# A change to a kernel

A Trainium2 kernel in raw Bass. Each change is traced through the code before it is run; then its result is given, and at the end why.

## The inputs

From the reference program:

~~~python
kernel_name = 'mk_xattn_ffn_d2_seqx_r8_39a107'
~~~

The reference program's inputs, by name, type and shape:

~~~text
x: float32 [64, 64, 256]
ctx_1024: float32 [64, 64, 128]
fside_BxSx2_0: float32 [64, 64, 2]
L0_xattn_Wq: float32 [256, 256]
L0_xattn_Wkv: float32 [128, 512]
L0_xattn_Wout: float32 [256, 256]
L0_xattn_bout: float32 [256]
L0_ffn_w_r: float32 [256]
L0_ffn_b_r: float32 []
L0_ffn_w1: float32 [256, 1024]
L0_ffn_b1: float32 [1024]
L0_ffn_w2: float32 [1024, 256]
L0_ffn_b2: float32 [256]
L1_xattn_Wq: float32 [256, 256]
L1_xattn_bq: float32 [256]
L1_xattn_Wk: float32 [128, 256]
L1_xattn_bk: float32 [256]
L1_xattn_Wv: float32 [128, 256]
L1_xattn_bv: float32 [256]
L1_xattn_Wkv_dca: float32 [128, 512]
L1_xattn_bkv_dca: float32 [512]
L1_xattn_qn_w: float32 [16]
L1_xattn_qn_b: float32 [16]
L1_xattn_kn_w: float32 [16]
L1_xattn_kn_b: float32 [16]
L1_xattn_kn_dca_w: float32 [16]
L1_xattn_kn_dca_b: float32 [16]
L1_xattn_Wo: float32 [256, 256]
L1_xattn_bo: float32 [256]
L1_ffn_gate_w: float32 [64, 256]
L1_ffn_wg: float32 [64, 256, 96]
L1_ffn_wu: float32 [64, 256, 96]
L1_ffn_wd: float32 [64, 96, 256]
~~~

## The kernel

This version passes the check below. Parts that the changes do not touch are left out, as marked.

~~~python
from contextlib import ExitStack
import numpy as np
import concourse.bass as bass
import concourse.mybir as mybir
F32 = mybir.dt.float32
U32 = mybir.dt.uint32
ALU = mybir.AluOpType
ACT = mybir.ActivationFunctionType
AX = mybir.AxisListType
P = 128
B, S, D = 64, 64, 256
C = 128
T = B * S
NT = T // P
KC = D // P
# ... lines 16 to 25 left out
FC = F // P
# ... lines 27 to 35 left out
E, TOPK, I, CAP = 64, 8, 96, 64
NP_E = E // 2
ROW = D + E
TAKEN = -3.0e38
NB_E = NP_E // 2
RING_E = 9
GOT_E = 6
GT = 4
# ... lines 44 to 103 left out
def first_attention(nc, ins, k, bank):
    with ExitStack() as stack:
# ... lines 106 to 137 left out
        b_turn, b_qk, b_pr, b_o, b_s = bank(0), bank(1), bank(2), bank(3), bank(4, 4)
        DEPTH = 5
        k.a_x1, k.a_raw1 = a_x1, a_raw1
        PARTS = len(x_in)
# ... lines 142 to 149 left out
        def sync(sp):
            def load_x(c):
                part = slice(c * NT // PARTS, (c + 1) * NT // PARTS)
# ... lines 153 to 359 left out
        def vector(dve):
            dve.wait_ge(a_const, 16 * len(consts))
            angles = ang[:, :].rearrange("p (m f) -> p m f", f=2)
            dve.tensor_tensor(angles, stretch(pos[:, :, :].rearrange("p t a -> p (t a)"), 2), spread(freq[:, :], 2 * NT),
                              ALU.mult).then_inc(a_angles, 1)
            dve.wait_ge(a_angles, 1)
            dve.tensor_scalar(whole[:, :], ang[:, :], 1.0 / TWO_PI, ROUND, ALU.mult, ALU.add).then_inc(a_angles, 1)
            dve.wait_ge(a_angles, 2)
            dve.tensor_scalar(whole[:, :], whole[:, :], ROUND, -TWO_PI, ALU.subtract, ALU.mult).then_inc(a_angles, 1)
            dve.wait_ge(a_angles, 3)
            dve.tensor_tensor(ang[:, :], ang[:, :], whole[:, :], ALU.add).then_inc(a_angles, 1)
            dve.wait_ge(a_angles, 4)
            dve.scalar_tensor_tensor(out=mirror[:, :], in0=ang[:, :], scalar=-1.0, in1=ang[:, :],
                                     op0=ALU.mult, op1=ALU.min).then_inc(a_angles, 1)
            dve.wait_ge(a_angles, 5)
            dve.tensor_scalar(mirror[:, :], mirror[:, :], float(np.pi / 2), None, ALU.add).then_inc(a_angles, 1)
# ... lines 376 to 383 left out
            def step(n, i, u, on):
                t, a, w, f = n, n - 2, n - 3, n - 4
                v = 1 - u
                if on[0]:
                    if later(t, 2):
                        dve.wait_ge(a_xnT, t - 1)
                    dve.tensor_scalar(xn[:, u, :], tile_of(k.xres, t), column_of(k.rstd, t), column_of(k.nmr, t),
                                      ALU.mult, ALU.add).then_inc(a_xn, 1)
# ... lines 392 to 400 left out
                if on[0]:
# ... lines 402 to 405 left out
                    for dst, src, table in ((part_a, heads, cos_t), (part_b, heads[:, :, :, ::-1], sin_t)):
                        here = table[:, t, :, :] if isinstance(t, int) else table[:, bass.ds(t, 1), :, :].rearrange("p a f e -> p (a f) e")
                        dve.tensor_tensor(dst[:, u, :].rearrange("p (h f e) -> p h f e", f=HD0 // 2, e=2), src,
                                          here.rearrange("p (a f) e -> p a f e", a=1).to_broadcast([P, 2 * H0, HD0 // 2, 2]),
                                          ALU.mult).then_inc(a_rope, 1)
                if on[4]:
                    dve.wait_ge(a_out, f + 1)
                    dve.wait_ge(a_bias, f + 1)
                    dve.tensor_tensor(tile_of(k.xres, f), b_turn[:, D:2 * D], tile_of(k.xres, f), ALU.add).then_inc(a_x1, 1)
# ... lines 415 to 421 left out
                if on[3]:
# ... lines 423 to 425 left out
                    dve.tensor_tensor(att[:, v, :].rearrange("p (n h d) -> p n h d", n=NHP0, h=2),
                                      o3[:, :, 0:2 * HD0].rearrange("p n (h d) -> p n h d", h=2),
                                      rcp[:, :].rearrange("p (n h a) -> p n h a", h=2, a=1).to_broadcast([P, NHP0, 2, HD0]),
                                      ALU.mult).then_inc(a_att, 1)
            return step
        return Stage(z.signals, sync=sync, gpsimd=gpsimd, tensor=tensor, scalar=scalar, vector=vector)
def kept_feed_forward(nc, ins, k, bank):
    with ExitStack() as stack:
# ... lines 434 to 452 left out
        hid = z.sb("f_hid", [P, 2, FC, P])
# ... lines 454 to 461 left out
        b_row, b_xs, b_pick, b_h, b_y, b_back = bank(4), bank(5), bank(6), [bank(7), bank(1)], bank(0), [bank(2), bank(3)]
        k.f_centred, k.f_raw, k.f_x2, k.f_xsTc, k.f_pickTc = f_centred, f_raw, f_x2, f_xsTc, f_pickTc
        def gpsimd(pool):
            pool.memset(pick[:, :, :, :], 0.0).then_inc(f_fill, 1)
            pool.wait_ge(k.loaded, 16 * len(k.later_loads))
            pool.tensor_tensor(k.vb_col[:, :], k.vb_cols[:, 0:KC], k.vb_cols[:, KC:2 * KC], ALU.add).then_inc(k.g_vbcol, 1)
# ... lines 468 to 470 left out
            while width:
# ... lines 472 to 474 left out
                pool.tensor_tensor(dst, src[:, :, 0:width], src[:, :, width:2 * width], ALU.add).then_inc(f_centre, 1)
# ... lines 476 to 478 left out
            pool.tensor_scalar(means, means, -1.0 / HD1, None, ALU.mult).then_inc(f_centre, 1)
            pool.wait_ge(f_centre, done + 1)
            pool.tensor_tensor(heads, heads, stretch(means, HD1), ALU.add).then_inc(f_centred, 1)
        def tensor(pe):
            pe.wait_ge(k.loaded, 16 * len(k.later_loads))
            def rank_rows(q, v):
# ... lines 485 to 487 left out
                for j in range(2):
                    mm = pe.transpose(b_row[:, j * P:(j + 1) * P], score[:, v, j:j + 1].to_broadcast([P, P]), k.ident[:, :])
                mm.then_inc(f_row, 1)
            def step(n, i, u, on, ranked=False):
# ... lines 492 to 495 left out
                def up(half):
                    if later(m, 1):
                        pe.wait_ge(f_gelu, FC * (m - 1) + 4 * half + 4)
                    for c in range(4 * half, 4 * half + 4):
                        for d in range(KC):
                            mm = pe.matmul(b_h[half][:, (c % 4) * P:(c % 4 + 1) * P], k.w1[:, d, c * P:(c + 1) * P],
                                           xs_t[:, u, d, :], start=(d == 0), stop=(d == KC - 1))
                    mm.then_inc(f_h, 1)
# ... lines 504 to 506 left out
                if on[3]:
# ... lines 508 to 510 left out
                    for j in range(2):
                        rows = slice(64 * j, 64 * j + 64)
                        mm = pe.matmul(b_back[j][:, 0:D], pick_t[rows, v, j, :], ys[rows, v, :], start=True, stop=True)
                        mm.then_inc(f_returned, 1)
                if on[2]:
                    up(1)
                if on[1]:
# ... lines 518 to 521 left out
                    for j in range(2):
                        for c in range(KC):
                            mm = pe.matmul(b_xs[:, c * P + j * 64:c * P + j * 64 + 64], xn[:, v, j, c * P:(c + 1) * P],
                                           pick[:, v, j, j * 64:j * 64 + 64], start=True, stop=True)
                    mm.then_inc(f_xsT, 1)
                    for j in range(2):
                        mm = pe.transpose(b_pick[:, j * P:(j + 1) * P], pick[:, v, j, :], k.ident[:, :])
                    mm.then_inc(f_pickT, 1)
                if on[2]:
# ... lines 531 to 534 left out
                    for c in range(FC):
                        if c % 4 == 0:
                            pe.wait_ge(f_gelu, FC * m + c + 4)
                        mm = pe.matmul(b_y[:, 0:D], hid[:, u, c, :], k.w2[:, c, :], start=(c == 0), stop=(c == FC - 1))
                    mm.then_inc(f_y, 1)
            return step, rank_rows
        def scalar(act):
            act.wait_ge(k.loaded, 16 * len(k.later_loads))
            def step(n, i, u, on):
                q, m = n - 1, n - 2
                v = 1 - u
                if on[2]:
                    if later(m, 2):
                        act.wait_ge(f_y, m - 1)
                    for c in range(FC):
                        if c % 4 == 0:
                            act.wait_ge(f_h, 2 * m + c // 4 + 1)
                        act.activation(hid[:, u, c, :], b_h[c // 4][:, (c % 4) * P:(c % 4 + 1) * P], ACT.Gelu_apprx_tanh,
                                       bias=k.b1[:, c:c + 1]).then_inc(f_gelu, 1)
                if on[1]:
                    act.wait_ge(f_xsT, q + 1)
                    if later(q, 2):
                        act.wait_ge(f_h, 2 * (q - 1))
                    act.activation(xs_t[:, v, :, :].rearrange("p c s -> p (c s)"), b_xs[:, 0:KC * P],
                                   ACT.Copy).then_inc(f_xsTc, 1)
                    act.wait_ge(f_pickT, q + 1)
                    if later(q, 2):
                        act.wait_ge(f_returned, 2 * (q - 1))
                    act.activation(pick_t[:, v, :, :].rearrange("p j s -> p (j s)"), b_pick[:, 0:2 * P],
                                   ACT.Copy).then_inc(f_pickTc, 1)
            return step
        def vector(dve):
            dve.wait_ge(f_fill, 1)
            dve.wait_ge(k.loaded, 16 * len(k.later_loads))
            def step(n, i, u, on):
                r, q, m, f = n, n - 1, n - 2, n - 3
                v = 1 - u
                if on[1]:
                    dve.wait_ge(f_row, q + 1)
                    for j in range(2):
# ... lines 575 to 578 left out
                        dve.scalar_tensor_tensor(out=junk2[:, j, :], in0=row, scalar=own, in1=k.same[:, :], op0=ALU.is_gt,
                                                 op1=ALU.mult, accum_out=above[:, v, j:j + 1]).then_inc(f_above_done, 1)
                        dve.wait_ge(f_above_done, t + 1)
                        dve.scalar_tensor_tensor(out=junk2[:, j, :], in0=row, scalar=own, in1=k.earlier[:, :], op0=ALU.is_equal,
                                                 op1=ALU.mult, accum_out=tied[:, v, j:j + 1]).then_inc(f_tied_done, 1)
                    if later(q, 2):
                        dve.wait_ge(f_pickT, q - 1)
                    for j in range(2):
                        t = 2 * q + j
                        dve.wait_ge(f_tied_done, t + 1)
                        dve.tensor_scalar(pick[:, v, j, j * 64:j * 64 + 64], k.slot[:, :], above[:, v, j:j + 1],
                                          tied[:, v, j:j + 1], ALU.subtract, ALU.is_equal).then_inc(f_pick_done, 1)
                if on[3]:
                    dve.wait_ge(f_returned, 2 * f + 2)
                    for j in range(2):
                        t = 2 * f + j
                        dve.tensor_tensor(tile_of(k.xres, t), b_back[j][:, 0:D], tile_of(k.xres, t), ALU.add).then_inc(f_x2, 1)
                if on[0]:
                    if later(r, 2):
                        dve.wait_ge(f_xsT, r - 1)
                    for j in range(2):
                        t = 2 * r + j
                        dve.tensor_scalar(xn[:, u, j, :], tile_of(k.xres, t), column_of(k.rstd, t), column_of(k.nmr, t),
                                          ALU.mult, ALU.add).then_inc(f_xn_done, 1)
# ... lines 603 to 615 left out
                if on[2]:
# ... lines 617 to 619 left out
                    dve.tensor_tensor(ys[:, u, :], b_y[:, 0:D], k.b2[:, :], ALU.add).then_inc(f_ys_done, 1)
            return step
        return Stage(z.signals, gpsimd=gpsimd, tensor=tensor, scalar=scalar, vector=vector)
def second_attention(nc, ins, k, bank):
    with ExitStack() as stack:
# ... lines 625 to 642 left out
        halves = z.sb("g_halves", [P, 2, NHP1, 4, HD1])
# ... lines 644 to 655 left out
        b_turn, b_qk, b_v, b_pr = bank(4), bank(5), bank(6), bank(7)
# ... lines 657 to 685 left out
        def gpsimd(pool):
# ... lines 687 to 692 left out
            for h in range(2):
                rows = slice(64 * h, 64 * h + 64)
                for kind in range(2):
                    w = 4 * HD1 + 2 * kind + h
                    for u in range(2):
                        ones = v_bd[rows, u, :, :, w:w + 1].rearrange("p b n a -> p (b n) a")
                        pool.tensor_scalar(ones, ones, k.kind[rows, kind:kind + 1], None, ALU.add).then_inc(g_fill, 1)
                pool.wait_ge(g_fill, 4 + 4 * (h + 1))
            pool.wait_ge(k.g_obias, 1)
            def step(n, i, u, on):
                t, tk, w = n, n - 1, n - 3
                v = 1 - u
                if on[0]:
                    pool.wait_ge(g_xn_s, t + 1)
                    pool.tensor_tensor(tile_of(k.xres, t), tile_of(k.xres, t), out_bias[:, :], ALU.add).then_inc(g_bias, 1)
                if on[1]:
# ... lines 709 to 711 left out
                    pool.tensor_tensor(
# ... lines 713 to 715 left out
                        ALU.mult).then_inc(g_kbd, 1)
                if on[3]:
# ... lines 718 to 720 left out
                    pool.tensor_tensor(att[:, v, :].rearrange("p (n w) -> p n w", n=NHP1),
                                       halves[:, v, :, 0:2, :].rearrange("p n w d -> p n (w d)"),
                                       halves[:, v, :, 2:4, :].rearrange("p n w d -> p n (w d)"), ALU.add).then_inc(g_att_s, 1)
# ... lines 724 to 829 left out
        def scalar(act):
# ... lines 831 to 836 left out
            def step(n, i, u, on, squared=False):
# ... lines 838 to 855 left out
                if on[0]:
# ... lines 857 to 859 left out
                    act.activation(xn_t[:, u, :, :].rearrange("p c q -> p (c q)"), b_turn[:, 0:D], ACT.Copy).then_inc(g_xnTc, 1)
                if on[3]:
                    exps(1)
                if on[4]:
# ... lines 864 to 866 left out
                    act.activation(att_t[:, u, :, :].rearrange("p c q -> p (c q)"), b_turn[:, 0:D], ACT.Copy).then_inc(g_attTc, 1)
# ... lines 868 to 879 left out
                if on[2]:
# ... lines 881 to 883 left out
                    for h in range(2):
                        rows = slice(64 * h, 64 * h + 64)
                        act.activation(v_bd[rows, u, :, :, 0:4 * HD1].rearrange("p b n (e f d) -> p f e (b n) d", e=2, f=2)[:, h],
                                       b_v[rows, :].rearrange("p (e m d) -> p e m d", e=2, d=HD1), ACT.Copy).then_inc(g_vc, 1)
            return step, square
        def vector(dve):
            dve.wait_ge(k.f_centred, 1)
            def head(n, i, u, on):
                t, tk = n, n - 1
                v = 1 - u
                if on[0]:
                    if later(t, 2):
                        dve.wait_ge(g_xnT, t - 1)
                    dve.tensor_scalar(xn[:, u, :], tile_of(k.xres, t), column_of(k.rstd, t), column_of(k.nmr, t),
                                      ALU.mult, ALU.add).then_inc(g_xn_s, 1)
                if on[1]:
                    dve.wait_ge(g_sq_s, tk + 1)
                    dve.tensor_reduce(var[:, v, :], sq[:, v, :].rearrange("p (h d) -> p h d", d=HD1), AX.X, ALU.add).then_inc(g_var_s, 1)
            def rest(n, i, u, on):
# ... lines 903 to 910 left out
                if on[1]:
# ... lines 912 to 914 left out
                    dve.tensor_tensor(hat[:, v, :].rearrange("p (h d) -> p h d", d=HD1), qk[:, v, :].rearrange("p (h d) -> p h d", d=HD1),
                                      stretch(hrstd[:, v, :], HD1), ALU.mult).then_inc(g_hat_s, 1)
                if on[2]:
                    if later(a, 2):
                        dve.wait_ge(g_prT, 2 * a - 2)
                    for kind, cols, count in kinds:
                        dve.wait_ge(g_top_s, 2 * a + kind + 1)
                        dve.tensor_tensor(su[:, :, cols], sc[:, :, cols], stretch(top[:, kind, :], count), ALU.subtract).then_inc(g_sub_s, 1)
                if on[4]:
                    dve.wait_ge(g_out, f + 1)
                    dve.wait_ge(g_bias, f + 1)
                    dve.tensor_tensor(tile_of(k.xres, f), b_turn[:, D:2 * D], tile_of(k.xres, f), ALU.add).then_inc(g_x3, 1)
# ... lines 927 to 933 left out
                if on[3]:
# ... lines 935 to 937 left out
                    dve.tensor_tensor(halves[:, v, :, :, :],
                                      o3[:, :, 0:4 * HD1].rearrange("p n (w d) -> p n w d", d=HD1),
                                      rcp[:, :, :].rearrange("p n (w a) -> p n w a", a=1).to_broadcast([P, NHP1, 4, HD1]),
                                      ALU.mult).then_inc(g_div, 1)
                if on[0]:
# ... lines 943 to 945 left out
                    dve.tensor_tensor(qk[:, u, :], b_qk[:, :], k.wcen[:, 4 * D:6 * D], ALU.add).then_inc(g_qk_s, 1)
# ... lines 947 to 951 left out
def route(nc, ins, k, bank, table):
    with ExitStack() as stack:
        z = Scope(nc, stack)
        row = z.sb("r_row", [P, NT // GT, GT, ROW])
        xn_t = z.sb("r_xn_t", [P, 2, GT, KC, P])
        best = z.sb("r_best", [P, 2, GT, TOPK])
        neg = z.sb("r_neg", [P, 2, GT])
        marked = z.sb("r_marked", [P, 2, GT, E])
        ex = z.sb("r_ex", [P, 2, GT, E])
        chosen = z.sb("r_chosen", [P, 2, GT, E])
        total, share = z.sb("r_total", [P, 2, GT]), z.sb("r_share", [P, 2, GT])
        vals = z.sb("r_vals", [P, 2, GT, E])
# ... lines 964 to 968 left out
        b_turn, b_log, b_vals = [bank(0), bank(1)], [bank(5), bank(6)], [bank(2), bank(3)]
        k.r_found = r_found
        groups = NT // GT
# ... lines 972 to 976 left out
        def sync(sp):
            sp.wait_ge(k.g_x3, NT)
            for g in range(groups):
                sp.wait_ge(r_xn, GT * (g + 1))
                sp.wait_ge(r_w, g + 1)
                for h in range(2):
                    sp.dma_start(rows_of(table, g, h), row[:, g, h::2, :]).then_inc(k.rows_set, 16)
                load_experts(sp, ins, k, g)
        def gpsimd(pool):
            for g in range(groups):
# ... lines 987 to 989 left out
                pool.tensor_tensor(row[:, g, :, D:ROW], chosen[:, v, :, :], stretch(share[:, v, :], E),
                                   ALU.mult).then_inc(r_w, 1)
        def tensor(pe):
            def step(n):
                g = n
                if g < groups:
                    if not g:
                        pe.wait_ge(k.g_sub_s, 2 * NT)
                    for j in range(GT):
                        pe.wait_ge(r_xn, GT * g + j + 1)
                        if j % 2 == 0 and g:
                            pe.wait_ge(r_xnTc, 2 * (g - 1) + j // 2 + 1)
                        for c in range(KC):
                            m = pe.transpose(b_turn[j // 2][:, ((j % 2) * KC + c) * P:((j % 2) * KC + c + 1) * P],
                                             row[:, g, j, c * P:(c + 1) * P], k.ident[:, :])
# ... lines 1005 to 1007 left out
                if 0 <= g < groups:
                    v = g % 2
                    pe.wait_ge(r_xnTc, 2 * g + 2)
                    if g >= 2:
                        pe.wait_ge(r_marked_s, GT * (g - 1))
                        pe.wait_ge(r_ex_s, GT * (g - 1))
                    for j in range(GT):
# ... lines 1015 to 1019 left out
                if 0 <= g < groups:
# ... lines 1021 to 1024 left out
                    for p in range(GT // 2):
                        m = pe.transpose(b_vals[v][:, p * P:(p + 1) * P],
                                         vals[:, v, 2 * p:2 * p + 2, :].rearrange("p j e -> p (j e)"), k.ident[:, :])
                    m.then_inc(r_valsT, 1)
            return step
        def scalar(act):
            def normalise(g):
                act.wait_ge(k.shifted, 1 + (EARLY_R_SUMS if tile_in(g, GT - 1) < EARLY_R else LATE_R_SUMS))
                for j in range(GT):
                    t = tile_in(g, j)
                    act.activation(row[:, g, j, 0:D], tile_of(k.xres, t), ACT.Identity, bias=column_of(k.nmr, t),
                                   scale=column_of(k.rstd, t)).then_inc(r_xn, 1)
            def step(n):
                g = n
                if g < groups:
                    for h in range(2):
                        act.wait_ge(r_xnT, 2 * g + h + 1)
                        act.activation(xn_t[:, g % 2, 2 * h:2 * h + 2, :, :].rearrange("p j c q -> p (j c q)"),
                                       b_turn[h][:, :], ACT.Copy).then_inc(r_xnTc, 1)
                if n + 1 < groups:
                    normalise(n + 1)
                g = n - 1
                if 0 <= g < groups:
                    v = g % 2
                    act.wait_ge(r_neg_s, g + 1)
                    act.wait_ge(r_log, g + 1)
                    act.wait_ge(r_marked_s, GT * (g + 1))
                    if g >= 2:
                        act.wait_ge(r_chosen_s, g - 1)
                    for j in range(GT):
                        act.activation(ex[:, v, j, :], b_log[v][:, j * E:(j + 1) * E], ACT.Exp,
                                       bias=neg[:, v, j:j + 1]).then_inc(r_ex_s, 1)
                g = n - 3
                if 0 <= g < groups:
                    act.wait_ge(r_valsT, g + 1)
                    act.activation(k.found[:, g * 2 * P:(g + 1) * 2 * P], b_vals[g % 2][:, 0:2 * P], ACT.Copy).then_inc(r_found, 1)
            return step, normalise
        def vector(dve):
            def step(n):
                g = n - 1
                if 0 <= g < groups:
                    v = g % 2
                    dve.wait_ge(r_log, g + 1)
                    for j in range(GT):
                        dve.max(best[:, v, j, :], b_log[v][:, j * E:(j + 1) * E]).then_inc(r_best_s, 1)
                    dve.wait_ge(r_best_s, GT * (g + 1))
                    if g >= 2:
                        dve.wait_ge(r_ex_s, GT * (g - 1))
                    dve.tensor_scalar(neg[:, v, :], best[:, v, :, 0], -1.0, None, ALU.mult).then_inc(r_neg_s, 1)
                    for j in range(GT):
                        dve.match_replace(marked[:, v, j, :], best[:, v, j, :], b_log[v][:, j * E:(j + 1) * E],
                                          TAKEN).then_inc(r_marked_s, 1)
                g = n - 2
                if 0 <= g < groups:
                    v = g % 2
                    dve.wait_ge(r_marked_s, GT * (g + 1))
                    if g >= 2:
                        dve.wait_ge(r_valsT, g - 1)
                        dve.wait_ge(r_w, g - 1)
                    dve.scalar_tensor_tensor(out=vals[:, v, :, :], in0=marked[:, v, :, :], scalar=TAKEN,
                                             in1=stretch(k.countdown[:, GT * g:GT * g + GT], E),
                                             op0=ALU.is_equal, op1=ALU.mult).then_inc(r_vals_s, 1)
                    dve.wait_ge(r_ex_s, GT * (g + 1))
                    dve.scalar_tensor_tensor(out=chosen[:, v, :, :], in0=marked[:, v, :, :], scalar=TAKEN,
                                             in1=ex[:, v, :, :], op0=ALU.is_equal, op1=ALU.mult).then_inc(r_chosen_s, 1)
                    dve.wait_ge(r_chosen_s, g + 1)
                    dve.tensor_reduce(total[:, v, :], chosen[:, v, :, :], AX.X, ALU.add).then_inc(r_total_s, 1)
                    dve.wait_ge(r_total_s, g + 1)
                    dve.reciprocal(share[:, v, :], total[:, v, :]).then_inc(r_share_s, 1)
            return step
        return Stage(z.signals, sync=sync, gpsimd=gpsimd, tensor=tensor, scalar=scalar, vector=vector)
def load_experts(sp, ins, k, n):
    wide, down = 4 * KC * 2 * I, 4 * D
    sp.dma_start(k.w_gu[:, n % RING_E, :, :, :].rearrange("p e c i -> p (e c i)"),
                 ins["experts_in"][:, n * wide:(n + 1) * wide]).then_inc(k.w_in[n % RING_E], 16)
    sp.dma_start(k.w_d[:, n % RING_E, :, :].rearrange("i e d -> i (e d)"),
                 ins["experts_out"][:, n * down:(n + 1) * down]).then_inc(k.w_in[n % RING_E], 16)
def fill_slots(nc, ins, k, bank, stack):
# ... lines 1103 to 1123 left out
    def sync(sp):
        for n in range(NT // GT, RING_E):
            load_experts(sp, ins, k, n)
    def vector(dve):
        dve.wait_ge(k.r_found, NT // GT)
        first_of(dve, k.found[:, :], best, s_max, s_rep)
        dve.wait_ge(s_backc, 1)
        first_of(dve, both[:, :], first[:, 0, :], s_max2, s_rep2)
        dve.wait_ge(s_max2, rounds)
        dve.tensor_copy(first[:, 1, :], first[:, 0, :]).then_inc(s_dup, 1)
        dve.wait_ge(s_last, 1)
        for h in range(2):
            rows = slice(64 * h, 64 * h + 64)
            dve.tensor_copy(value[rows, :], bank(2)[rows, 0:E].rearrange("p (j e) -> p j e", e=2)[:, :, h]).then_inc(s_value_s, 1)
        dve.wait_ge(s_value_s, 2)
        dve.scalar_tensor_tensor(out=empty[:, :], in0=value[:, :], scalar=0.0, in1=k.row_number[:, :],
                                 op0=ALU.is_equal, op1=ALU.mult).then_inc(s_empty_s, 1)
        dve.tensor_scalar(name[:, :], value[:, :], -1.0, float(T), ALU.mult, ALU.add).then_inc(s_name_s, 1)
        dve.wait_ge(s_empty_s, 1)
        dve.wait_ge(s_name_s, 1)
        dve.tensor_tensor(k.token[:, :], empty[:, :], name[:, :], ALU.add).then_inc(s_token, 1)
        dve.wait_ge(s_token, 1)
        dve.scalar_tensor_tensor(out=k.move[:, :], in0=k.token[:, :], scalar=-1.0, in1=k.spare_row[:, :],
                                 op0=ALU.mult, op1=ALU.add).then_inc(s_move, 1)
        dve.wait_ge(s_move, 1)
    def tensor(pe):
        pe.wait_ge(s_max, rounds)
        pe.transpose(bank(0)[0:CAP, 0:P], best[:, :], k.ident[:, :]).then_inc(s_turn, 1)
        pe.wait_ge(s_turnc, 1)
        for h in range(2):
            m = pe.transpose(bank(1)[0:E, h * CAP:(h + 1) * CAP], best_t[:, h * E:(h + 1) * E], k.ident[0:CAP, 0:CAP])
        m.then_inc(s_back, 1)
        pe.wait_ge(s_dup, 1)
        pe.transpose(bank(2)[:, 0:E], first[:, :, :].rearrange("e a c -> e (a c)"), k.ident[0:E, 0:E]).then_inc(s_last, 1)
    def scalar(act):
        act.wait_ge(s_turn, 1)
        act.activation(best_t[:, :], bank(0)[0:CAP, 0:P], ACT.Copy).then_inc(s_turnc, 1)
        act.wait_ge(s_back, 1)
        act.activation(both[:, :], bank(1)[0:E, 0:P], ACT.Copy).then_inc(s_backc, 1)
    return Stage(z.signals, sync=sync, tensor=tensor, scalar=scalar, vector=vector)
def experts(nc, ins, k, bank, out, table):
    with ExitStack() as stack:
        z = Scope(nc, stack)
        idx = k.idx
        to = z.sb("e_to", [P, NB_E, 2], U32)
        got = z.sb("e_got", [P, GOT_E, 2, ROW])
        got_t = z.sb("e_got_t", [P, 2, 2, KC, P])
        twin = z.sb("e_twin", [P, 2, 2, 2, P])
        count, front = z.sb("e_count", [P, 2, 2, 2]), z.sb("e_front", [P, 2, 2])
        again = z.sb("e_again", [P, 2, 2])
        shift = z.sb("e_shift", [P, 2, 2])
        act_g = z.sb("e_act_g", [P, 2, 2, I])
        hid = z.sb("e_hid", [P, 2, 2, I])
        hid_t = z.sb("e_hid_t", [I, 2, 2, P])
        part = z.sb("e_part", [P, 2, 2, D])
        add = z.sb("e_add", [P, 2, 2, D])
        (e_idx_s, e_got0, e_got1, e_got2, e_got3, e_got4, e_got5, e_gotT, e_gotTc, e_row, e_twin_s, e_front_s, e_again_s, e_shift_s, e_to_s,
         e_gu, e_silu, e_hid_s, e_hidT, e_hidTc, e_y, e_part_s, e_sum, e_add_s, e_added
         ) = z.sems(
             "e_idx_s e_got0 e_got1 e_got2 e_got3 e_got4 e_got5 e_gotT e_gotTc e_row e_twin_s e_front_s e_again_s e_shift_s e_to_s "
             "e_gu e_silu e_hid_s e_hidT e_hidTc e_y e_part_s e_sum e_add_s e_added")
        got_in = [e_got0, e_got1, e_got2, e_got3, e_got4, e_got5]
        b_turn, b_row, b_gu, b_hid, b_y, b_sum = bank(0), bank(1), [bank(2), bank(3)], bank(4), bank(5), bank(6)
# ... lines 1187 to 1193 stand in the diff
            def gather(n, p):
                if n >= GOT_E:
                    pool.wait_ge(e_gotT, n - GOT_E + 1)
                    pool.wait_ge(e_hid_s, 4 * (n - GOT_E + 1))
                pool.indirect_dma_start(out=got[:, n % GOT_E, p, :], out_offset=None, in_=table[:, :],
                                        in_offset=bass.IndirectOffsetOnAxis(ap=idx[:, 2 * n + p:2 * n + p + 1], axis=0)
                                        ).then_inc(got_in[n % GOT_E], 16)
            pool.wait_ge(k.rows_set, 32 * (NT // GT))
            pool.wait_ge(k.pads, 16 * 4)
            pool.wait_ge(k.out_set, 16 * NT)
            pool.wait_ge(e_idx_s, 1)
            for n in range(GOT_E - 1):
                for p in range(2):
                    gather(n, p)
            for n in range(NB_E):
                pool.wait_ge(e_to_s, n + 1)
                pool.wait_ge(e_add_s, n + 1)
                if n:
                    pool.wait_ge(e_added, 32 * n)
                for p in range(2):
                    pool.indirect_dma_start(out=out[:, :], out_offset=bass.IndirectOffsetOnAxis(ap=to[:, n, p:p + 1], axis=0),
                                            in_=add[:, n % 2, p, :], in_offset=None, compute_op=ALU.add).then_inc(e_added, 16)
                for p in range(2):
                    if n + GOT_E - 1 < NB_E:
# ... lines 1218 to 1338 stand in the diff
def program(nc, ins, out, table):
    with ExitStack() as stack:
        z = Scope(nc, stack)
        psum = stack.enter_context(nc.psum_tensor("bank", [P, 8 * BANK], F32))
        def bank(first, count=1):
            return psum[:, first * BANK:(first + count) * BANK]
        k = Shared()
        k.out = out
        k.xres = z.sb("xres", [P, NT, D])
        k.raw = z.sb("raw", [P, NT, 6])
        k.mean2, k.apart, k.square = z.sb("mean2", [P, NT]), z.sb("apart", [P, NT]), z.sb("square", [P, NT])
        k.spread2, k.var, k.lnv = z.sb("spread2", [P, NT]), z.sb("var", [P, NT]), z.sb("lnv", [P, NT])
        k.rstd, k.nmr = z.sb("rstd", [P, NT]), z.sb("nmr", [P, NT])
        k.ident = z.sb("ident", [P, P])
        k.ln_eps = z.sb("ln_eps", [P, 1])
        k.zero = z.sb("zero", [P, ROW])
        k.vb_col, k.out_bias, k.head_eps = z.sb("g_vb_col", [P, KC]), z.sb("g_out_bias", [P, D]), z.sb("g_head_eps", [P, 1])
        k.wcen = z.sb("wcen", [P, 6 * D])
        k.wo1, k.wv1 = z.sb("wo1", [P, KC, D]), z.sb("wv1", [P, 2, 2, P])
        k.vb_cols, k.bo1 = z.sb("vb_cols", [P, 2 * KC]), z.sb("bo1", [P, D])
        k.norms, k.kind, k.head_mask1 = z.sb("norms", [P, 6]), z.sb("kind", [P, 2]), z.sb("head_mask1", [P, HR1])
        k.gate = z.sb("gate", [P, KC, E])
        k.countdown = z.sb("countdown", [P, NT])
        k.row_number, k.spare_row, k.second = z.sb("row_number", [P, NP_E]), z.sb("spare_row", [P, NP_E]), z.sb("second", [P, 1])
        k.token, k.move, k.idx = z.sb("token", [P, NP_E]), z.sb("move", [P, NP_E]), z.sb("e_idx", [P, NP_E], U32)
        own = Scope(nc, stack)
        k.loaded, k.zeroed, k.pads, k.out_set, k.rows_set = own.sems(
            "loaded zeroed pads out_set rows_set")
        early = Scope(nc, stack)
        k.summed, k.ln_done, k.scaled, k.shifted, k.g_vbcol, k.g_vbo, k.g_obias = early.sems(
            "summed ln_done scaled shifted g_vbcol g_vbo g_obias")
        ring = Scope(nc, stack, "right")
        k.w_in = ring.sems(" ".join(f"e_w{n}" for n in range(RING_E)))
        f = kept_feed_forward(nc, ins, k, bank)
        r = route(nc, ins, k, bank, table)
        a = first_attention(nc, ins, k, bank)
        g = second_attention(nc, ins, k, bank)
        k.w_gu, k.w_d = ring.sb("e_w_gu", [P, RING_E, 4, KC, 2 * I]), ring.sb("e_w_d", [I, RING_E, 4, D])
        k.found = ring.sb("found", [P, T // 2])
        s = fill_slots(nc, ins, k, bank, stack)
        keys = slice(4 * D + D, 6 * D)
        k.later_loads += [
            (k.wcen[:, 0:KC * D].rearrange("p (c n) -> p c n", c=KC), ins["L1_xattn_Wq"].rearrange("(c p) n -> p c n", p=P)),
            (k.wcen[:, 2 * D:3 * D], ins["main_k_w"]), (k.wcen[:, 3 * D:4 * D], ins["L1_xattn_Wkv_dca"][:, 0:D]),
            (k.wcen[:, 4 * D:5 * D], over_rows(ins["L1_xattn_bq"]))] + [
            (k.wcen[b * S + first:b * S + first + count, keys], over_rows(bias, count))
            for b in range(2) for first, count, bias in ((0, MAIN, ins["main_k_b"]), (MAIN, DCA, ins["L1_xattn_bkv_dca"][0:D]))] + [
# ... lines 1386 to 1391 left out
            (k.row_number[:, :], ins["row_number"]), (k.spare_row[:, :], ins["spare_row"]), (k.second[:, :], ins["second"])]
# ... lines 1393 to 1395 left out
        routing = NT // GT + 3
# ... lines 1397 to 1421 left out
        def _(pe):
# ... lines 1423 to 1433 left out
            for c in range(KC):
                m = pe.matmul(bank(0)[:, 0:D], k.vb_col[:, c:c + 1].to_broadcast([P, P]), k.wo1[:, c, :],
# ... lines 1436 to 1456 left out
        def _(act):
# ... lines 1458 to 1494 left out
            act.preload_act_table(ACT.Silu)
            s.scalar(act)
        @block.vector
        def _(dve):
# ... lines 1499 to 1513 left out
            dve.tensor_tensor(k.out_bias[:, :], bank(0)[:, 0:D], k.bo1[:, :], ALU.add).then_inc(k.g_obias, 1)
# ... lines 1515 to 1576 left out
def shape_constants():
# ... lines 1578 to 1581 left out
    return {
        "ident": np.eye(P, dtype=np.float32),
# ... lines 1584 to 1590 left out
        "second": (p >= CAP)[:, None].astype(np.float32),
# ... lines 1592 to 1597 left out
def lay_out(a):
# ... lines 1599 to 1604 left out
    for part, left, right in (("w", "L1_xattn_Wk", "L1_xattn_Wv"), ("b", "L1_xattn_bk", "L1_xattn_bv")):
        both = np.concatenate([np.asarray(laid.pop(left)), np.asarray(laid.pop(right))], axis=-1)
        heads = both.reshape(both.shape[:-1] + (H1, 2, HD1))
        for n, name in enumerate(("main_k_", "main_v_")):
            laid[name + part] = np.ascontiguousarray(heads[..., n, :]).reshape(both.shape[:-1] + (D,))
# ... lines 1610 to 1617 left out
    laid["experts_in"] = np.ascontiguousarray(
        gate_up.reshape(2, E, KC, P, I).transpose(3, 1, 2, 0, 4).reshape(P, E * KC * 2 * I))
# ... lines 1620 to 1635 left out
~~~

## The check

Each version is built for the chip and then run in the instruction-level simulator with its race detector on. The run must end, and the outputs must be finite and agree with the reference within bounds. A version can fail by a data race, a semaphore race, a deadlock, NaN or inf, wrong values, a read of memory that it has not written, or a refusal by the build. The simulator fills memory that was never written with NaN and refuses most reads of bytes that still belong to an earlier tile. The race detector takes semaphore waits and drains, with what follows from them, as order. Queue order serves between TensorE's matmuls and transposes, except in the row-tile case below; on another engine it does not order a compute instruction's write after an earlier compute instruction's read, whatever the distance. It also counts as data races, when nothing orders them, two engines on one PSUM bank and 32-partition quadrant, reads included; two matmuls from different row tiles of one tiling mode into one bank and quadrant; and two Pool instructions in which different Q7 cores both read or both write the same 16 partitions, the cores being counted from each operand's start partition. A wait on an engine's compute instruction covers its earlier compute instructions. Most reads of SBUF or PSUM bytes last written under another tensor's name are refused, padding included.

## Change 1, to the kernel above

~~~diff
--- before.py
+++ after.py
@@ -1187,7 +1187,7 @@
         halves = [slice(0, CAP), slice(CAP, P)]
         def sync(sp):
             for n in range(RING_E, NB_E):
-                sp.wait_ge(e_gu, n - RING_E + 1)
+                sp.wait_ge(e_gu, 2 * (n - RING_E + 1))
                 sp.wait_ge(e_y, n - RING_E + 1)
                 load_experts(sp, ins, k, n)
         def gpsimd(pool):
@@ -1218,121 +1218,157 @@
                         gather(n + GOT_E - 1, p)
             pool.wait_ge(e_added, 32 * NB_E)
         def tensor(pe):
-            for n in range(NB_E + 1):
-                v, w, m = n % 2, (n - 1) % 2, n - 1
-                if n < NB_E:
-                    pe.wait_ge(got_in[n % GOT_E], 32 * (n // GOT_E + 1))
-                    if n:
-                        pe.wait_ge(e_gotTc, n)
-                    for p in range(2):
-                        for c in range(KC):
-                            mm = pe.transpose(b_turn[:, (p * KC + c) * P:(p * KC + c + 1) * P],
-                                              got[:, n % GOT_E, p, c * P:(c + 1) * P], k.ident[:, :])
-                    mm.then_inc(e_gotT, 1)
-                    if n:
-                        pe.wait_ge(e_twin_s, 4 * n)
-                    for p in range(2):
-                        mm = pe.transpose(b_row[:, p * P:(p + 1) * P], k.token[:, 2 * n + p:2 * n + p + 1].to_broadcast([P, P]),
-                                          k.ident[:, :])
-                    mm.then_inc(e_row, 1)
+            def token_rows(n):
                 if n:
-                    pe.wait_ge(e_hidTc, n)
-                    if n >= 2:
-                        pe.wait_ge(e_part_s, n - 1)
-                    for p in range(2):
-                        for e in range(2):
-                            mm = pe.matmul(b_y[halves[e], p * D:(p + 1) * D], hid_t[:, w, p, halves[e]],
-                                           k.w_d[:, m % RING_E, 2 * p + e, :], start=True, stop=True)
-                    mm.then_inc(e_y, 1)
-                if n < NB_E:
+                    pe.wait_ge(e_twin_s, 4 * n)
+                for p in range(2):
+                    mm = pe.transpose(b_row[:, p * P:(p + 1) * P], k.token[:, 2 * n + p:2 * n + p + 1].to_broadcast([P, P]),
+                                      k.ident[:, :])
+                mm.then_inc(e_row, 1)
+            def gathered(n):
+                pe.wait_ge(got_in[n % GOT_E], 32 * (n // GOT_E + 1))
+                if n:
+                    pe.wait_ge(e_gotTc, n)
+                for p in range(2):
+                    for c in range(KC):
+                        mm = pe.transpose(b_turn[:, (p * KC + c) * P:(p * KC + c + 1) * P],
+                                          got[:, n % GOT_E, p, c * P:(c + 1) * P], k.ident[:, :])
+                mm.then_inc(e_gotT, 1)
+            def gate_and_up(n, p):
+                v = n % 2
+                if p == 0:
                     pe.wait_ge(e_gotTc, n + 1)
                     pe.wait_ge(k.w_in[n % RING_E], 32 * (n // RING_E + 1))
                     if n >= 2:
                         pe.wait_ge(e_hid_s, 4 * (n - 1))
+                for c in range(KC):
+                    for e in range(2):
+                        mm = pe.matmul(b_gu[v][halves[e], p * 2 * I:(p + 1) * 2 * I], got_t[:, v, p, c, halves[e]],
+                                       k.w_gu[:, n % RING_E, 2 * p + e, c, :], start=(c == 0), stop=(c == KC - 1))
+                mm.then_inc(e_gu, 1)
+            def back(m):
+                w = m % 2
+                pe.wait_ge(e_hidTc, m + 1)
+                if m:
+                    pe.wait_ge(e_part_s, m)
+                for p in range(2):
+                    for e in range(2):
+                        mm = pe.matmul(b_y[halves[e], p * D:(p + 1) * D], hid_t[:, w, p, halves[e]],
+                                       k.w_d[:, m % RING_E, 2 * p + e, :], start=True, stop=True)
+                mm.then_inc(e_y, 1)
+            def merged(m):
+                w = m % 2
+                pe.wait_ge(e_part_s, m + 1)
+                pe.wait_ge(e_twin_s, 4 * (m + 1))
+                if m:
+                    pe.wait_ge(e_add_s, m)
+                for p in range(2):
+                    for q in range(2):
+                        mm = pe.matmul(b_sum[:, p * D:(p + 1) * D], twin[:, w, q, p, :], part[:, w, q, :],
+                                       start=(q == 0), stop=(q == 1))
+                mm.then_inc(e_sum, 1)
+            def hidden(n):
+                v = n % 2
+                if n:
+                    pe.wait_ge(e_hidTc, n)
+                for p in range(2):
+                    pe.wait_ge(e_hid_s, 4 * n + 2 * p + 2)
+                    mm = pe.transpose(b_hid[0:I, p * P:(p + 1) * P], hid[:, v, p, :], k.ident[:, :])
+                mm.then_inc(e_hidT, 1)
+            token_rows(0)
+            gathered(0)
+            gate_and_up(0, 0)
+            gate_and_up(0, 1)
+            hidden(0)
+            for n in range(1, NB_E):
+                gathered(n)
+                back(n - 1)
+                gate_and_up(n, 0)
+                merged(n - 1)
+                gate_and_up(n, 1)
+                token_rows(n)
+                hidden(n)
+            back(NB_E - 1)
+            merged(NB_E - 1)
+        def scalar(act):
+            def turned(n):
+                act.wait_ge(e_gotT, n + 1)
+                if n >= 2:
+                    act.wait_ge(e_gu, 2 * (n - 1))
+                act.activation(got_t[:, n % 2, :, :, :].rearrange("p j c q -> p (j c q)"), b_turn[:, :], ACT.Copy).then_inc(e_gotTc, 1)
+            def gated(n, p):
+                v = n % 2
+                act.wait_ge(e_gu, 2 * n + p + 1)
+                if n >= 2:
+                    act.wait_ge(e_hid_s, 4 * (n - 1))
+                act.activation(act_g[:, v, p, :], b_gu[v][:, 2 * p * I:(2 * p + 1) * I], ACT.Silu).then_inc(e_silu, 1)
+            def to_add(m):
+                act.wait_ge(e_sum, m + 1)
+                if m >= 2:
+                    act.wait_ge(e_added, 32 * (m - 1))
+                act.activation(add[:, m % 2, :, :].rearrange("p j d -> p (j d)"), b_sum[:, :], ACT.Copy).then_inc(e_add_s, 1)
+            def hidden(n):
+                act.wait_ge(e_hidT, n + 1)
+                if n >= 2:
+                    act.wait_ge(e_y, n - 1)
+                act.activation(hid_t[:, n % 2, :, :].rearrange("i j q -> i (j q)"), b_hid[0:I, 0:2 * P], ACT.Copy).then_inc(e_hidTc, 1)
+            turned(0)
+            gated(0, 0)
+            gated(0, 1)
+            hidden(0)
+            for n in range(1, NB_E):
+                turned(n)
+                gated(n, 0)
+                gated(n, 1)
+                to_add(n - 1)
+                hidden(n)
+            to_add(NB_E - 1)
+        def vector(dve):
+            def matches(n):
+                v = n % 2
+                dve.wait_ge(e_row, n + 1)
+                if n >= 2:
+                    dve.wait_ge(e_sum, n - 1)
+                for q in range(2):
                     for p in range(2):
-                        for c in range(KC):
-                            for e in range(2):
-                                mm = pe.matmul(b_gu[v][halves[e], p * 2 * I:(p + 1) * 2 * I], got_t[:, v, p, c, halves[e]],
-                                               k.w_gu[:, n % RING_E, 2 * p + e, c, :], start=(c == 0), stop=(c == KC - 1))
-                    mm.then_inc(e_gu, 1)
-                if n:
-                    pe.wait_ge(e_part_s, n)
-                    pe.wait_ge(e_twin_s, 4 * n)
-                    if n >= 2:
-                        pe.wait_ge(e_add_s, n - 1)
-                    for p in range(2):
-                        for q in range(2):
-                            mm = pe.matmul(b_sum[:, p * D:(p + 1) * D], twin[:, w, q, p, :], part[:, w, q, :],
-                                           start=(q == 0), stop=(q == 1))
-                    mm.then_inc(e_sum, 1)
-                if n < NB_E:
-                    pe.wait_ge(e_hid_s, 4 * (n + 1))
-                    if n:
-                        pe.wait_ge(e_hidTc, n)
-                    for p in range(2):
-                        mm = pe.transpose(b_hid[0:I, p * P:(p + 1) * P], hid[:, v, p, :], k.ident[:, :])
-                    mm.then_inc(e_hidT, 1)
-        def scalar(act):
-            for n in range(NB_E + 1):
-                v, w, m = n % 2, (n - 1) % 2, n - 1
-                if n < NB_E:
-                    act.wait_ge(e_gotT, n + 1)
-                    if n >= 2:
-                        act.wait_ge(e_gu, n - 1)
-                    act.activation(got_t[:, v, :, :, :].rearrange("p j c q -> p (j c q)"), b_turn[:, :], ACT.Copy).then_inc(e_gotTc, 1)
-                    act.wait_ge(e_gu, n + 1)
-                    if n >= 2:
-                        act.wait_ge(e_hid_s, 4 * (n - 1))
-                    act.activation(act_g[:, v, :, :], b_gu[v][:, 0:4 * I].rearrange("p (j w i) -> p j w i", j=2, w=2)[:, :, 0, :],
-                                   ACT.Silu).then_inc(e_silu, 1)
-                if n:
-                    act.wait_ge(e_sum, n)
-                    if n >= 3:
-                        act.wait_ge(e_added, 32 * (n - 2))
-                    act.activation(add[:, w, :, :].rearrange("p j d -> p (j d)"), b_sum[:, :], ACT.Copy).then_inc(e_add_s, 1)
-                if n < NB_E:
-                    act.wait_ge(e_hidT, n + 1)
-                    if n >= 2:
-                        act.wait_ge(e_y, n - 1)
-                    act.activation(hid_t[:, v, :, :].rearrange("i j q -> i (j q)"), b_hid[0:I, 0:2 * P], ACT.Copy).then_inc(e_hidTc, 1)
-        def vector(dve):
+                        dve.tensor_scalar(twin[:, v, q, p, :], b_row[:, p * P:(p + 1) * P], k.token[:, 2 * n + q:2 * n + q + 1],
+                                          None, ALU.is_equal, ALU.add, accum_out=count[:, v, q, p:p + 1]).then_inc(e_twin_s, 1)
+                dve.wait_ge(e_twin_s, 4 * (n + 1))
+                for p in range(2):
+                    dve.tensor_scalar(front[:, v, p:p + 1], count[:, v, p, p:p + 1], -1.0, k.second[:, 0:1],
+                                      ALU.add, ALU.mult).then_inc(e_front_s, 1)
+                dve.wait_ge(e_front_s, 2 * (n + 1))
+                dve.tensor_copy(again[:, v, 0:1], front[:, v, 0:1]).then_inc(e_again_s, 1)
+                dve.tensor_scalar(again[:, v, 1:2], front[:, v, 1:2], count[:, v, 1, 0:1], 0.5, ALU.add, ALU.is_gt).then_inc(e_again_s, 1)
+                dve.wait_ge(e_again_s, 2 * (n + 1))
+                dve.tensor_tensor(shift[:, v, :], again[:, v, :], k.move[:, 2 * n:2 * n + 2], ALU.mult).then_inc(e_shift_s, 1)
+                dve.wait_ge(e_shift_s, n + 1)
+                dve.tensor_tensor(to[:, n, :], shift[:, v, :], k.token[:, 2 * n:2 * n + 2], ALU.add).then_inc(e_to_s, 1)
+            def hidden(n):
+                v = n % 2
+                if n >= 2:
+                    dve.wait_ge(e_hidT, n - 1)
+                for p in range(2):
+                    dve.wait_ge(e_silu, 2 * n + p + 1)
+                    for h in range(2):
+                        e = D + 2 * (2 * n + p) + h
+                        dve.scalar_tensor_tensor(out=hid[halves[h], v, p, :], in0=act_g[halves[h], v, p, :],
+                                                 scalar=got[halves[h], n % GOT_E, p, e:e + 1],
+                                                 in1=b_gu[v][halves[h], (2 * p + 1) * I:(2 * p + 2) * I],
+                                                 op0=ALU.mult, op1=ALU.mult).then_inc(e_hid_s, 1)
+            def parts(m):
+                dve.wait_ge(e_y, m + 1)
+                if m >= 2:
+                    dve.wait_ge(e_sum, m - 1)
+                dve.tensor_copy(part[:, m % 2, :, :].rearrange("p j d -> p (j d)"), b_y[:, :]).then_inc(e_part_s, 1)
             dve.tensor_copy(idx[:, :], k.token[:, :]).then_inc(e_idx_s, 1)
-            for n in range(NB_E + 1):
-                v, w, m = n % 2, (n - 1) % 2, n - 1
-                if n:
-                    dve.wait_ge(e_y, n)
-                    if n >= 3:
-                        dve.wait_ge(e_sum, n - 2)
-                    dve.tensor_copy(part[:, w, :, :].rearrange("p j d -> p (j d)"), b_y[:, :]).then_inc(e_part_s, 1)
-                if n < NB_E:
-                    dve.wait_ge(e_silu, n + 1)
-                    if n >= 2:
-                        dve.wait_ge(e_hidT, n - 1)
-                    for p in range(2):
-                        for h in range(2):
-                            e = D + 2 * (2 * n + p) + h
-                            dve.scalar_tensor_tensor(out=hid[halves[h], v, p, :], in0=act_g[halves[h], v, p, :],
-                                                     scalar=got[halves[h], n % GOT_E, p, e:e + 1],
-                                                     in1=b_gu[v][halves[h], (2 * p + 1) * I:(2 * p + 2) * I],
-                                                     op0=ALU.mult, op1=ALU.mult).then_inc(e_hid_s, 1)
-                    dve.wait_ge(e_row, n + 1)
-                    if n >= 2:
-                        dve.wait_ge(e_sum, n - 1)
-                    for q in range(2):
-                        for p in range(2):
-                            dve.tensor_scalar(twin[:, v, q, p, :], b_row[:, p * P:(p + 1) * P], k.token[:, 2 * n + q:2 * n + q + 1],
-                                              None, ALU.is_equal, ALU.add, accum_out=count[:, v, q, p:p + 1]).then_inc(e_twin_s, 1)
-                    dve.wait_ge(e_twin_s, 4 * (n + 1))
-                    for p in range(2):
-                        dve.tensor_scalar(front[:, v, p:p + 1], count[:, v, p, p:p + 1], -1.0, k.second[:, 0:1],
-                                          ALU.add, ALU.mult).then_inc(e_front_s, 1)
-                    dve.wait_ge(e_front_s, 2 * (n + 1))
-                    dve.tensor_copy(again[:, v, 0:1], front[:, v, 0:1]).then_inc(e_again_s, 1)
-                    dve.tensor_scalar(again[:, v, 1:2], front[:, v, 1:2], count[:, v, 1, 0:1], 0.5, ALU.add, ALU.is_gt).then_inc(e_again_s, 1)
-                    dve.wait_ge(e_again_s, 2 * (n + 1))
-                    dve.tensor_tensor(shift[:, v, :], again[:, v, :], k.move[:, 2 * n:2 * n + 2], ALU.mult).then_inc(e_shift_s, 1)
-                    dve.wait_ge(e_shift_s, n + 1)
-                    dve.tensor_tensor(to[:, n, :], shift[:, v, :], k.token[:, 2 * n:2 * n + 2], ALU.add).then_inc(e_to_s, 1)
+            matches(0)
+            hidden(0)
+            for n in range(1, NB_E):
+                parts(n - 1)
+                hidden(n)
+                matches(n)
+            parts(NB_E - 1)
         return Stage(z.signals, sync=sync, gpsimd=gpsimd, tensor=tensor, scalar=scalar, vector=vector)
 def over_rows(vector, rows=P):
     return vector.rearrange("(a d) -> a d", a=1).to_broadcast([rows, vector.shape[0]])
~~~

### Trace

1. The diff, in order.
 - `sync`: the reload wait on `e_gu` becomes `2 * (n - RING_E + 1)`; this touches ring slots `n % 9` of `k.w_gu` and `k.w_d`.
 - `tensor`: one loop becomes helpers. `gate_and_up(n, p)` increments `e_gu` once per `p` and writes `b_gu[v]` (bank 2 or 3). `merged(n - 1)` sits between the two calls, `token_rows(n)` moves after them, and the `hidden` waits are split by `p`.
 - `scalar`: `gated(n, p)` replaces one Silu over both pairs with two, each incrementing `e_silu`. `turned`, `to_add` and `hidden` keep their work.
 - `vector`: `matches(0)` now precedes `hidden(0)`. `hidden` waits on `e_silu` at `2 * n + p + 1` per pair. `parts` is renamed work on `b_y` and `part`.

2. Weight reload. `NB_E` is 64/2/2 = 16 and `RING_E` is 9, so n runs 9 to 15. For n = 9 the waits are `e_gu >= 2` and `e_y >= 1`. `e_gu` reaches 2 after `gate_and_up(0, 1)`, the last reader of `k.w_gu` slot 0. For n = 15 the wait is 14, which `gate_and_up(6, 1)` raises; that is the last reader of slot 6 before the reload. `e_y` covers `k.w_d` as before. The doubled count matches two increments per trip, so slot reuse is ordered.

3. Counts for `got_t`. `turned(n)` waits `e_gu >= 2 * (n - 1)` for n >= 2. At n = 2 the value is 2, both pairs of trip 0, which used half v = 0. At n = 15 it is 28, both pairs of trip 13. Half v is free when it is rewritten.

4. Could the helpers deadlock? Trip 0: `token_rows(0)` and `gathered(0)` have no wait on a later item; ScalarE's `turned(0)` gives `e_gotTc` 1; `gate_and_up` gives `e_gu` 1 and 2; Silu gives 1 and 2. DVE does `matches(0)` from `e_row` 1, then `hidden(0)`, giving `e_hid_s` 4; PE's `hidden(0)` gives `e_hidT` 1 and ScalarE gives `e_hidTc` 1.
 Trip 1: `back(0)` needs `e_hidTc` 1, met; `parts(0)` gives `e_part_s` 1; `merged(0)` needs that and `e_twin_s` 4, met. `gate_and_up(1, 1)` follows and `gated(1, 1)` needs `e_gu` 4. `to_add(0)` needs `e_sum` 1, already issued. `token_rows(1)` needs `e_twin_s` 4.
 Trip 15 repeats this, with `back(15)` and `merged(15)` needing `e_hidTc` 16, `e_part_s` 16 and `e_twin_s` 64, each produced. No cycle appears.

5. Pool side. The scatter of trip n waits `e_to_s` and `e_add_s` at n + 1. `to_add(m)` waits `e_added >= 32 * (m - 1)` for m >= 2, so at m = 2 it is 32, the two DMAs of trip 0. Gather n >= 6 waits `e_gotT` at n - 5 and `e_hid_s` at 4(n - 5), covering the transposes and the scalar reads from `got`. These formulas agree with unchanged increment counts of four per trip on `e_hid_s`.

6. `b_hid`, `hid`, `twin`, `part`. PE's `hidden(n)` waits `e_hidTc >= n` before rewriting bank 4, so ScalarE has finished reading it. It waits `4 * n + 2 * p + 2`: for n = 0 the values are 2 and 4, pair by pair; DVE writes only `hid` in SBUF, which is not a bank conflict with `b_hid`. DVE's `hidden(2)` waits `e_hidT >= 1`. `matches(2)` waits `e_sum >= 1`, and `parts(2)` also `e_sum >= 1`. Each reuse has its wait.

7. `b_row`, `b_y`, `b_sum`. `token_rows(1)` waits `e_twin_s >= 4`, the last read of bank 1 in trip 0. `back(m)` waits `e_part_s >= m`, and `merged(m)` waits `e_add_s >= m`. At m = 1 both are 1, so banks 5 and 6 are released by their readers first.

8. Now `b_gu[v]`. `b_gu` is `[bank(2), bank(3)]`, one bank each. With I = 96, pair 0 writes columns 0:192 and pair 1 writes 192:384 of the same bank, on partitions 0:64 and 64:128, hence all four quadrants. The question is whether anything holds `gate_and_up(n, 1)` until ScalarE has finished `gated(n, 0)`.
 - The waits in `gate_and_up` stand under `if p == 0:`: `e_gotTc`, `k.w_in` and, for n >= 2, `e_hid_s >= 4 * (n - 1)`. For p = 1 there is none.
 - In trip 0, `gate_and_up(0, 0)` raises `e_gu` to 1 and `gate_and_up(0, 1)` starts writing bank 2, columns 192:384. ScalarE's `act.wait_ge(e_gu, 2 * n + p + 1)` is `e_gu >= 1`, so it reads bank 2, columns 0:96, with no order against those matmuls.
 - PE's first wait on something after `e_silu` is `e_hid_s >= 2` in `hidden(0)`, issued after both pairs. It cannot order the pair 1 matmuls.
 - In trips 1 to 15, `merged(n - 1)` stands between, but it waits only on `e_part_s`, `e_twin_s` and `e_add_s` of earlier trips. On DVE, `parts(n - 1)` comes before `hidden(n)`, so `e_part_s` says nothing about trip n's Silu.
 Disjoint columns do not help: the Trainium skill's PSUM page states that collisions go by bank and 32-partition quadrant, whatever the bytes. This is an unordered TensorE write against a ScalarE read.

9. The same bank has further conflicts. After `e_silu >= 1`, DVE's `hidden(0)` reads bank 2, columns 96:192, for pair 0. ScalarE's `gated(0, 1)` needs only `e_gu >= 2` and reads columns 192:288 of bank 2. Neither waits for the other, so two engines read one bank and quadrant unordered. The pair 1 matmuls are likewise unordered against DVE's pair 0 read. The removed code had one `e_gu` increment after both pairs and one Silu over both before DVE's `e_silu >= n + 1`, which separated all three engines.

10. Other outcomes. Operands are legal: the Silu slice is 96 contiguous columns into `act_g[:, v, p, :]`, the same tensor shapes are kept, and no memory is added. `e_silu` at `2n + p + 1` has a single incrementing engine in order, so no semaphore race shows. The values would also be right if the accesses merely interleaved at byte level, since the columns are disjoint.

11. Weighing: the deadlock, reuse and count questions close. The unordered accesses to banks 2 and 3 exist in every trip, starting at trip 0, with TensorE against ScalarE as the first pair met. The race detector counts that as a data race, so the expected failure is a PSUM bank conflict.

Verdict before the run: it fails with a data race (chance of passing: 3 in 100).

### Result

The version failed with a data race.

~~~text
RaceCondition: Single-core race (core 0)
WRITE(e_twin) without proper synchronization with prior op READ(r_row) that updates rows_set to 128, but this WRITE only waited on rows_set >= 0. The prior op is SDMA packets on HWDGE queue of SP (qSPDynamicHW) engines 0,1,2,3,4,5,6,7,8,9,10,11,12,13,14,15 (#284 on engine 0).
Prior Instruction I-295 :  SP DMACopy out=[dt.float32@table_set+901120:[[320, 128], [40960, 2], [1, 320]]] in=[dt.float32@r_row_set+4160:[[10240, 128], [640, 2], [1, 320]]] queue=qSPDynamicHW mode=Copy oob_is_err=True cce_op=AluOpType.bypass single_packet=False ant_dge_precooked=True  update:S[rows_set]+=16
Current Instruction I-5965 : DVE TensorScalarPtr wait:S[e_row]>=1 out=[dt.float32@e_twin_set:[[1024, 128], [1, 128]], dt.float32@e_count_set:[[8, 128], [1, 1]]] in=[dt.float32@bank_set+512:[[4096, 128], [1, 128]], dt.float32@token_set:[[32, 128], [1, 1]]] op0=AluOpType.is_equal reverse0=False op1=AluOpType.add reverse1=False apply_transpose=False is_tensor_scalar_addr=False is_scalar_tensor_tensor=False is_tensor_tensor_scan=False negate_second_output=False  update:S[e_twin_s]++1
~~~

## Trying a fix

DVE's first write of `twin`, waiting only on `e_row` >= 1, reuses bytes of route's `row`. The prior SP DMA reads `row` and raises `rows_set` to 128; the write's knowledge is `rows_set` >= 0. Formerly `got_in[0]` >= 32 preceded `e_row`, and Pool issues gathers after `rows_set` >= 256 and `e_idx_s`. The change puts `token_rows(0)` before `gathered(0)` and `matches(0)` before `hidden(0)`, losing that chain. Swapping the two PE calls restores that order and keeps `matches(0)` early. Steps 8 and 9 found a second, real fault: pairs share a `b_gu` bank. Index it by `p`. `hidden(n - 1)` already waits `e_hid_s` >= 4n before trip n, so both banks are free then.

~~~diff
--- before.py
+++ after.py
@@ -1244,5 +1244,5 @@
                 for c in range(KC):
                     for e in range(2):
-                        mm = pe.matmul(b_gu[v][halves[e], p * 2 * I:(p + 1) * 2 * I], got_t[:, v, p, c, halves[e]],
+                        mm = pe.matmul(b_gu[p][halves[e], p * 2 * I:(p + 1) * 2 * I], got_t[:, v, p, c, halves[e]],
                                        k.w_gu[:, n % RING_E, 2 * p + e, c, :], start=(c == 0), stop=(c == KC - 1))
                 mm.then_inc(e_gu, 1)
@@ -1276,6 +1276,6 @@
                     mm = pe.transpose(b_hid[0:I, p * P:(p + 1) * P], hid[:, v, p, :], k.ident[:, :])
                 mm.then_inc(e_hidT, 1)
+            gathered(0)
             token_rows(0)
-            gathered(0)
             gate_and_up(0, 0)
             gate_and_up(0, 1)
@@ -1302,5 +1302,5 @@
                 if n >= 2:
                     act.wait_ge(e_hid_s, 4 * (n - 1))
-                act.activation(act_g[:, v, p, :], b_gu[v][:, 2 * p * I:(2 * p + 1) * I], ACT.Silu).then_inc(e_silu, 1)
+                act.activation(act_g[:, v, p, :], b_gu[p][:, 2 * p * I:(2 * p + 1) * I], ACT.Silu).then_inc(e_silu, 1)
             def to_add(m):
                 act.wait_ge(e_sum, m + 1)
@@ -1355,5 +1355,5 @@
                         dve.scalar_tensor_tensor(out=hid[halves[h], v, p, :], in0=act_g[halves[h], v, p, :],
                                                  scalar=got[halves[h], n % GOT_E, p, e:e + 1],
-                                                 in1=b_gu[v][halves[h], (2 * p + 1) * I:(2 * p + 2) * I],
+                                                 in1=b_gu[p][halves[h], (2 * p + 1) * I:(2 * p + 2) * I],
                                                  op0=ALU.mult, op1=ALU.mult).then_inc(e_hid_s, 1)
             def parts(m):
~~~

With the swap, `e_row` follows the first gather and so all of `rows_set`, covering `twin` and the smaller tensors after it. Pair 0 stays in bank 2 and pair 1 in bank 3, so matmuls, Silu and the DVE product of different pairs never share a bank. Counts and space are unchanged. Reuse across trips rests on `e_hid_s` >= 4n, which includes the Silu through `e_silu`. A further hidden memory overlap is the remaining risk, and looks small. Chance of passing: 90 in 100.

The patched version passed the check.

The run confirms the patch in the simulator; the patched version was not run on a chip. The swap and the new bank index were run together, so neither is proven alone, and no message ever named the bank fault. The swap cures the missing order, though it gives up running `token_rows(0)` and `matches(0)` during the first gather. `b_gu[p]` separates the pairs and leaves `e_hid_s >= 4 * (n - 1)` in `gate_and_up` redundant. No other place needs mending.

## Why change 1 failed

The deciding rule is that an engine's compute instruction may write memory taken over from a closed scope only once the DMAs that read it are known complete to that engine, here through their full completion count; the Trainium skill's DMA page says that an intermediate count does not tell which bytes have landed. Before the change DVE's trip 0 also waited on `e_silu`, a second chain back to the gather. On a chip the overwrite could put match flags into `table`; whether the timing ever exposes it was not tested.

The trace in hindsight. The outcome was reached by a wrong cause: step 8 decided it with banks 2 and 3, while the message names SBUF bytes.

Step 6, "Each reuse has its wait", is false: the first `twin` write has no wait that leads to `rows_set`. Step 11, "reuse and count questions close" and "TensorE against ScalarE as the first pair met", is false: the pair met is I-295 against I-5965. Step 4 noted `matches(0)` "from `e_row` 1" without asking what memory it overwrites. Step 1, "`token_rows(n)` moves after them", holds only from n = 1; it missed that `token_rows(0)` moves ahead of the `got_in` wait.

The bank fault of steps 8 and 9 follows from the code and the Trainium skill's PSUM page, but the message does not report it. The patched version lacks it: `b_gu[p]` gives each pair its own bank, and the wait for `e_hid_s` at `4 * n + 2 * p + 2` in PE's `hidden(n)` guards reuse in the next trip.

To carry over. When a change hoists an engine's first write into a scope that reuses an earlier stage's SBUF, follow that write's waits back to every earlier use of the old bytes, and for a DMA to its full completion count. A wait that moved behind it may have been the only link.
